# A change to a kernel

A Trainium2 kernel in raw Bass. Each change is traced through the code before it is run; then its result is given, and at the end why.

## The kernel

This version passes the check below. Parts that the changes do not touch are left out, as marked.

~~~python
from contextlib import ExitStack
import concourse.bass as bass
from concourse import mybir
F32 = mybir.dt.float32
F32R = mybir.dt.float32r
U8 = mybir.dt.uint8
U32 = mybir.dt.uint32
ALU = mybir.AluOpType
ACT = mybir.ActivationFunctionType
AX = mybir.AxisListType
P = 128
BATCH, SEQ, C = 16, 256, 128
T = BATCH * SEQ
TILES = T // P
CT = 4
CH = CT * P
NCH = T // CH
HB = 4
LN_EPS = 1e-5
LIN_EPS = 1e-15
NE = 8
NH = 16
D = C // NH
# ... lines 24 to 26 left out
BT = SEQ // P
# ... lines 28 to 30 left out
def stats_vector(v, nc, b, s, layer):
    done = s["stats"]
    n = 0
    mean, diff, var, sd, r, t = (b.ln[:, k, :] for k in range(6))
# ... lines 35 to 41 left out
    nc.vector.tensor_tensor(diff, diff, diff, ALU.mult).then_inc(done, 1)
    nc.vector.tensor_scalar(var, var, 1.0 / C, LN_EPS, ALU.mult, ALU.add).then_inc(done, 1)
    v.wait_ge(done, 6)
    nc.vector.scalar_tensor_tensor(var, diff, 0.25, var, ALU.mult, ALU.add).then_inc(s["var"], 1)
    v.wait_ge(s["sd"], 1)
    nc.vector.reciprocal(r, sd).then_inc(done, 1)
    v.wait_ge(done, 7)
    nc.vector.tensor_tensor(t, r, r, ALU.mult).then_inc(done, 1)
    v.wait_ge(done, 8)
    nc.vector.tensor_tensor(t, t, var, ALU.mult).then_inc(done, 1)
    v.wait_ge(done, 9)
    nc.vector.tensor_scalar(t, t, -0.5, 1.5, ALU.mult, ALU.add).then_inc(done, 1)
    v.wait_ge(done, 10)
    nc.vector.tensor_tensor(r, r, t, ALU.mult).then_inc(done, 1)
# ... lines 56 to 59 left out
def normalise(nc, b, out, tile):
    return nc.vector.tensor_scalar(out, b.x[:, tile, :], b.ln[:, 0, tile], b.ln[:, 4, tile],
                                   ALU.subtract, ALU.mult)
# ... lines 63 to 65 left out
FFN_XT, FFN_Y, FFN_YT = 4, 5, 6
def ffn_tensor(pe, nc, b, s):
    bank = b.banks
    def turn_x(c):
        pe.wait_ge(s["xn_ready"], c + 1)
        if not (isinstance(c, int) and c == 0):
            pe.wait_ge(s["x_split"], c)
        for j in range(CT):
            mm = pe.transpose(bank[:, FFN_XT, P * j:P * j + P], b.xn[:, j, :], b.ident[:, :])
        mm.then_inc(s["xt_full"], 1)
    def first(c):
        pe.wait_ge(s["x_split"], c + 1)
# ... lines 78 to 83 left out
    def middle(c, m):
        for k in range(HB):
# ... lines 86 to 89 left out
            mm = pe.matmul(bank[:, m, :], w, b.h_lo[:, k, :], start=False, stop=k == HB - 1)
        mm.then_inc(s["z_full"], 1)
    def last(c):
        pe.wait_ge(s["y_copied"], c + 1)
        for k in range(HB):
            pe.wait_ge(s["z_split"], 8 * c + 5 + k)
            pe.matmul(bank[:, FFN_Y, :], b.k2[:, k, :], b.g_hi[:, k, :], start=k == 0, stop=False)
            mm = pe.matmul(bank[:, FFN_Y, :], b.k2[:, k, :], b.g_lo[:, k, :], start=False, stop=k == HB - 1)
        mm.then_inc(s["y_full"], 1)
    def turn_y(c):
        pe.wait_ge(s["y_copied"], c + 2)
        pe.wait_ge(s["x_added"], c + 1)
        for j in range(CT):
            mm = pe.transpose(bank[:, FFN_YT, P * j:P * j + P], b.y[:, P * j:P * j + P], b.ident[:, :])
        mm.then_inc(s["yt_full"], 1)
# ... lines 105 to 125 left out
def ffn_scalar(act, nc, b, s):
    bank = b.banks
    stats_scalar(act, nc, b, s)
    act.sem_inc(s["y_copied"], 1)
    def x_hi(c):
        act.wait_ge(s["xt_full"], c + 1)
        nc.scalar.copy(b.xh[:, :], bank[:, FFN_XT, :]).then_inc(s["x_hi"], 1)
# ... lines 133 to 135 left out
    def y_copy(c):
        act.wait_ge(s["y_full"], c + 1)
# ... lines 138 to 158 left out
def ffn_vector(v, nc, b, s, layer):
    bank = b.banks
    stats_vector(v, nc, b, s, layer)
    v.sem_inc(s["x_added"], 1)
    def xn(c):
        if not (isinstance(c, int) and c == 0):
            v.wait_ge(s["xt_full"], c)
        for j in range(CT):
            ins = normalise(nc, b, b.xn[:, j, :], bass.ds(c * CT + j, 1))
        ins.then_inc(s["xn_ready"], 1)
    def x_lo(c):
        v.wait_ge(s["x_hi"], c + 1)
        nc.vector.tensor_tensor(b.xl[:, :], bank[:, FFN_XT, :], b.xh[:, :].bitcast(F32),
                                ALU.subtract).then_inc(s["x_split"], 1)
    def relu_lo(n, m, hi, lo):
        v.wait_ge(s["z_hi"], n + 1)
        nc.vector.scalar_tensor_tensor(lo[:, m, :], bank[:, m, :], 0.0, hi[:, m, :].bitcast(F32),
                                       ALU.max, ALU.subtract).then_inc(s["z_split"], 1)
    def add(c):
        v.wait_ge(s["yt_full"], c + 1)
        xs = b.xc[:, bass.ds(c, 1), :]
        nc.vector.tensor_tensor(xs, xs, bank[:, FFN_YT:FFN_YT + 1, :], ALU.add).then_inc(s["x_added"], 1)
        v.wait_ge(s["x_added"], c + 2)
        for j in range(CT):
            nc.vector.bn_stats(b.bn[:, bass.ds(c * CT + j, 1), :], b.x[:, bass.ds(c * CT + j, 1), :]).then_inc(b.bn_done, 1)
# ... lines 184 to 201 left out
            relu_lo(8 * i + 16 + m, m, b.h_hi, b.h_lo)
    relu_lo(8 * NCH - 4, 0, b.g_hi, b.g_lo)
    add(NCH - 2)
    for m in range(1, HB):
# ... lines 206 to 221 stand in the diff
                t = 2 * half + j
# ... lines 223 to 229 stand in the diff
                t = 2 * e + j
# ... lines 231 to 252 stand in the diff
    with act.Fori(0, NCH) as c:
        act.wait_ge(s["xt_full"], c + 1)
        nc.scalar.copy(b.xT[:, :], bank[:, LIN_XT, :]).then_inc(s["xt_ready"], 1)
        for half in range(2):
            act.wait_ge(s["kv_full"], 2 * c + half + 1)
            nc.scalar.activation(b.kv[:, 2 * half:2 * half + 2, 0:256],
                                 bank[:, LIN_KV + half, :].rearrange("p (t f) -> p t f", t=2),
# ... lines 260 to 310 stand in the diff
        sp.dma_start(b.w1_raw[:, :], b.W1[bass.ds(e, 1), :, :].rearrange("o c h -> (o c) h")).then_inc(s["weights_in"], 16)
        sp.dma_start(b.w2_raw[:, :, :],
                     b.W2[bass.ds(e, 1), :, :].rearrange("o (k p) c -> p (o k) c", p=P)).then_inc(s["weights_in"], 16)
def moe_gpsimd(pool, nc, b, s):
    w2 = b.w2_raw[:, :, :].rearrange("p k c -> p (k c)")
    def split(e, half, part):
        raw, w_hi, w_lo = ((b.w1_raw[:, :], b.w1h[:, half, :], b.w1l[:, half, :]) if part % 2 == 0 else
                           (w2, b.w2h[:, half, :], b.w2l[:, half, :]))
        if part < 2:
            nc.gpsimd.tensor_copy(w_hi, raw).then_inc(s["weights_hi"], 1)
        else:
            pool.wait_ge(s["weights_hi"], 2 * e + part - 1)
            nc.gpsimd.tensor_tensor(w_lo, raw, w_hi.bitcast(F32), ALU.subtract).then_inc(s["weights_split"], 1)
    def hi(n):
        pool.wait_ge(s["z_gelu"], HB * n + HI_GPSIMD + 1 + HB)
        pool.wait_ge(s["h_used"], HB * n + HI_GPSIMD + 1)
        pool.sem_inc(s["passed"], 1)
        nc.gpsimd.tensor_copy(b.h_hi[:, HI_GPSIMD, :], b.h_raw[:, HI_GPSIMD, :]).then_inc(s["hi_gpsimd"], 1)
    def expert(e, half):
        hi(NCH * e)
        pool.wait_ge(s["weights_in"], 32 * (e + 1) + 32)
        pool.wait_ge(s["h_used"], HB * NCH * e + HB)
        pool.sem_inc(s["passed"], 1)
# ... lines 334 to 338 left out
    pool.sem_inc(s["weights_split"], 2)
    pool.wait_ge(s["weights_in"], 32)
# ... lines 341 to 343 left out
    with pool.Fori(0, NE // 2 - 1) as pair:
        expert(2 * pair + 1, 1)
        expert(2 * pair + 2, 0)
    with pool.Fori(0, NCH) as c:
        hi(NCH * (NE - 1) + c)
def moe_tensor(pe, nc, b, s):
    bank = b.banks
# ... lines 351 to 368 stand in the diff
        xh, xl = b.xh_all[:, bass.ds(c * CH, CH)], b.xl_all[:, bass.ds(c * CH, CH)]
        pe.matmul(bank[:, m, :], wh, xh, start=True, stop=False)
        pe.matmul(bank[:, m, :], wl, xh, start=False, stop=False)
        pe.matmul(bank[:, m, :], wh, xl, start=False, stop=True).then_inc(s["z_full"], 1)
    def second(n, parity, m, half):
        y = bank[:, MOE_Y[parity], :]
# ... lines 375 to 381 left out
    def turn_y(n, parity):
        pe.wait_ge(s["y_copied"], n + 1 + 2)
        pe.wait_ge(s["x_added"], n + 1)
        for j in range(CT):
            mm = pe.transpose(bank[:, MOE_YT[parity], P * j:P * j + P], b.y[:, P * j:P * j + P], b.ident[:, :])
        mm.then_inc(s["yt_full"], 1)
    def step(e, c, parity, half, edge=None):
# ... lines 389 to 391 left out
        for m in range(HB):
# ... lines 393 to 396 left out
            second(n, parity, m, half)
            if m == 1 and edge != "start":
                turn_y(n - 1, 1 - parity)
    def expert(e, half, start=False, last=False):
        step(e, 0, 0, half, "start" if start else None)
        step(e, 1, 1, half)
        with pe.Fori(1, NCH // 2 - 1) as i:
            step(e, 2 * i, 0, half)
# ... lines 405 to 411 stand in the diff
    expert(0, 0, start=True)
    with pe.Fori(0, NE // 2 - 1) as pair:
        expert(2 * pair + 1, 1)
        expert(2 * pair + 2, 0)
    expert(NE - 1, 1, last=True)
    turn_y(NE * NCH - 1, 1)
def moe_scalar(act, nc, b, s):
    bank = b.banks
# ... lines 420 to 432 stand in the diff
        act.sem_inc(s["passed"], 1)
        nc.scalar.activation(b.h_raw[:, m, :], bank[:, m, :], ACT.Gelu,
                             bias=b.b1[:, bass.ds(4 * e + m, 1)]).then_inc(s["z_gelu"], 1)
    def hi(n, m):
        act.wait_ge(s["z_gelu"], HB * n + m + 1 + HB)
        act.wait_ge(s["h_used"], HB * n + m + 1)
        act.sem_inc(s["passed"], 1)
        nc.scalar.copy(b.h_hi[:, m, :], b.h_raw[:, m, :]).then_inc(s["hi_scalar"], 1)
# ... lines 441 to 447 left out
    def y_copy(n, e, parity):
        act.wait_ge(s["h_used"], HB * n + HB + HB)
        act.wait_ge(s["yt_full"], n + 1)
        act.sem_inc(s["passed"], 1)
        nc.scalar.activation(b.y[:, :], bank[:, MOE_Y[parity], :], ACT.Identity,
                             bias=b.b2[:, bass.ds(e, 1)]).then_inc(s["y_copied"], 1)
    def expert(e, last=False):
        with act.Fori(0, NCH // 2 - 1) as i:
            for parity in range(2):
                n = NCH * e + 2 * i + parity
                blocks(n + 1, e)
                y_copy(n, e, parity)
        blocks(NCH * e + NCH - 1, e)
        y_copy(NCH * e + NCH - 2, e, 0)
        if not last:
            blocks(NCH * e + NCH, e + 1)
        y_copy(NCH * e + NCH - 1, e, 1)
    blocks(0, 0)
# ... lines 466 to 486 stand in the diff
                                b.br[:, None, :].to_broadcast([P, CT, NE]), ALU.add).then_inc(s["lg_ready"], 1)
        v.wait_ge(s["lg_ready"], c + 2)
        v.sem_inc(s["passed"], 1)
# ... lines 490 to 528 stand in the diff
        elif m == HI_VECTOR:
            v.wait_ge(s["hi_vector"], n + 1)
        else:
            v.wait_ge(s["hi_gpsimd"], n + 1)
        nc.vector.tensor_tensor(b.h_lo[:, m, :], b.h_raw[:, m, :], b.h_hi[:, m, :].bitcast(F32),
                                ALU.subtract).then_inc(s["h_split"], 1)
    def hi(n):
        v.wait_ge(s["z_gelu"], HB * n + HI_VECTOR + 1 + HB)
        v.wait_ge(s["h_used"], HB * n + HI_VECTOR + 1)
        v.sem_inc(s["passed"], 1)
        nc.vector.tensor_copy(b.h_hi[:, HI_VECTOR, :], b.h_raw[:, HI_VECTOR, :]).then_inc(s["hi_vector"], 1)
    def add(n, e, c, parity):
        v.wait_ge(s["yt_full"], n + 2)
        v.wait_ge(s["x_added"], n + 2)
        for j in range(CT):
            xs = b.x[:, bass.ds(c * CT + j, 1), :]
            ins = nc.vector.scalar_tensor_tensor(xs, bank[:, MOE_YT[parity]:MOE_YT[parity] + 1, P * j:P * j + P],
# ... lines 546 to 551 stand in the diff
        if e is not None:
            add(n - 1, e, c, parity)
        hi(n + 1)
        lo(n + 1, 2)
        lo(n + 1, 3)
    def expert(e, previous):
# ... lines 558 to 560 left out
        with v.Fori(0, NCH // 2 - 1) as i:
            step(n + 2 * i + 2, e, 2 * i + 1, 1)
            step(n + 2 * i + 3, e, 2 * i + 2, 0)
    lo(0, 0)
    lo(0, 1)
# ... lines 566 to 571 stand in the diff
    n = NCH * (NE - 1)
    step(n, NE - 2, NCH - 1, 1)
    step(n + 1, NE - 1, 0, 0)
    with v.Fori(0, NCH // 2 - 2) as i:
        step(n + 2 * i + 2, NE - 1, 2 * i + 1, 1)
        step(n + 2 * i + 3, NE - 1, 2 * i + 2, 0)
# ... lines 578 to 586 stand in the diff
S_BANK, ST_BANK, PV_BANK = 0, 2, 6
QK = 96
S_SLOTS, ST_SLOTS, PV_SLOTS = 2, 2, 2
P_SLOTS = 6
def maxima(kind, g):
    return [("max", kind, g, h, t) for h in range(4 if kind in ("rec", "rnext") else 2) for t in range(BT)]
def step_order(own, mid, rec, prep, fin):
    kinds = (["own"] if own else []) + (["rec"] if rec else [])
# ... lines 595 to 661 left out
    before, last = pairs[-2], pairs[-1]
# ... lines 663 to 688 left out
    def add(self, key, k=1):
        self.n[key] = self.n.get(key, 0) + k
# ... lines 691 to 721 left out
STAGES = ("own", "mid", "rec", "fin", "prep")
def walk(k, stages, body, e=0):
    own, mid, rec, fin, prep = (name in stages for name in STAGES)
    k.own, k.mid, k.rec, k.fin, k.prep = own, mid, rec, fin, prep
# ... lines 726 to 730 left out
        k.add(name, int(name in stages))
# ... lines 732 to 737 left out
    before = dict(k.n)
# ... lines 739 to 756 left out
def att_tensor(pe, nc, b, s):
    bank = b.banks
# ... lines 759 to 765 left out
    def body(what, kind, g, u, t, e):
# ... lines 767 to 791 left out
        elif what == "turn":
            pe.wait_ge(s["shift_cols"], k.mark["shift_" + kind] + 1)
            cols = b.m_rec if kind in ("rec", "rnext") else b.m_own
            for j in range(BT):
                mm = pe.transpose(bank[:, st, tiles[j]], cols[:, j, 32 * g:32 * g + P].bitcast(F32), b.ident[:, :])
# ... lines 797 to 800 left out
        elif what == "unit":
# ... lines 802 to 805 left out
            for n in range(4):
# ... lines 807 to 812 left out
                mm = pe.matmul(bank[:, st + n // 2, SEQ * (n % 2):SEQ * (n % 2) + SEQ], lhs, rhs,
# ... lines 814 to 816 left out
        elif what == "pv":
# ... lines 818 to 822 left out
            for j in range(4):
# ... lines 824 to 826 left out
                mm = pe.matmul(bank[32 * j:32 * j + 32, pv_bank, 0:SEQ], val, b.p[:, first + j // 2, at:at + SEQ],
# ... lines 828 to 830 left out
        elif what == "flip":
            pe.wait_ge(s["pv_saved"], k.at("flip") + 1)
            for j in range(BT):
                mm = pe.transpose(bank[:, pv_bank, SEQ + P * j:SEQ + P * j + P],
# ... lines 835 to 839 left out
        elif what == "past":
            for n in range(PAST * BT):
                out = bank[:, st, P * n:P * n + P]
                pe.matmul(out, b.pastT[:, P * n:P * n + P], b.wrv[:, :], start=True, stop=False)
                mm = pe.matmul(out, b.ones[0:1, 0:P], b.brv[0:1, :], start=False, stop=True)
# ... lines 845 to 854 left out
        elif what == "prep" and kind == "x":
            pe.wait_ge(s["xn_ready"], k.at("prep") + 1)
            for j in range(BT):
                mm = pe.transpose(bank[:, st, tiles[j]], b.xn[:, j, :], b.ident[:, :])
            mm.then_inc(s["st_full"], 1)
            k.mark["xT"] = k.at("st")
        elif what == "prep" and kind == "v":
            for j in range(BT):
                mm = pe.matmul(bank[:, st, tiles[j]], b.xT[:, tiles[j]], b.wv[:, :], start=True, stop=True)
            mm.then_inc(s["st_full"], 1)
        elif what == "own" and kind == "ctx":
            pe.wait_ge(s["normed"], k.mark["flip_own"] + 1 + PV_SLOTS)
            for j in range(BT):
                mm = pe.transpose(bank[:, st, tiles[j]], b.ctx[:, j, :], b.ident[:, :])
# ... lines 869 to 873 left out
        elif what == "fin" and kind == "ctx":
            pe.wait_ge(s["normed"], k.mark["flip_start"] + PV_SLOTS)
            for j in range(BT):
                mm = pe.transpose(bank[:, st, tiles[j]], b.rctx[:, j, :], b.ident[:, :])
# ... lines 878 to 889 left out
def att_scalar(act, nc, b, s):
    bank = b.banks
# ... lines 892 to 944 left out
    nc.scalar.copy(b.k_own[QK:P, :, :], b.sel[QK:P, 0:NH, None].to_broadcast([32, NH, SEQ])).then_inc(s["sel_ready"], 1)
# ... lines 946 to 948 left out
def att_gpsimd(pool, nc, b, s):
    pool.wait_ge(b.loaded["att"], 16 * b.n_loads["att"])
    k = Counts()
    def body(what, kind, g, u, t, e):
        if what == "keep":
            if k.fin:
                pool.wait_ge(s["mix"], 3 * k.at("fin") + 3)
            if k.rec:
                pool.wait_ge(s["kept"], k.at("mid"))
                pool.sem_inc(s["passed"], 1)
                nc.gpsimd.tensor_copy(b.out_older[:, :], b.out_kept[:, :]).then_inc(s["kept_older"], 1)
                pool.wait_ge(s["kept_older"], k.at("rec") + 1)
            if k.mid:
                pool.wait_ge(s["st_free"], k.mark["out"] + 1 + ST_SLOTS)
                pool.sem_inc(s["passed"], 1)
# ... lines 964 to 966 left out
        elif kind == "k":
            pool.wait_ge(s["s_free"], k.at("s") + 1 + S_SLOTS)
            pool.sem_inc(s["passed"], 1)
            for h in range(4):
                out = b.k_rec[0:QK, 4 * g + h, :] if what == "past" else b.k_own[0:QK, 4 * g + h, :]
                width = PAST * SEQ if what == "past" else SEQ
                ins = nc.gpsimd.tensor_scalar(out, b.k_parts[0:QK, g, 0:width].bitcast(F32), b.headmask[0:QK, h:h + 1],
                                              1.0, ALU.mult, ALU.mult)
            ins.then_inc(s["masked"], 1)
    run_prologue(k, body)
    run_steps(pool, k, body)
def att_vector(v, nc, b, s, layer):
    bank = b.banks
    stats_vector(v, nc, b, s, layer)
    v.sem_inc(s["s_free"], S_SLOTS)
    v.sem_inc(s["normed"], PV_SLOTS)
    v.wait_ge(b.loaded["att"], 16 * b.n_loads["att"])
    nc.vector.tensor_copy(b.k_rec[QK:P, :, :].rearrange("p h (a n) -> p (h a) n", a=PAST),
                          b.sel[QK:P, NH:NH + NH * PAST, None].to_broadcast([32, NH * PAST, SEQ])).then_inc(s["sel_ready"], 1)
    nc.vector.tensor_scalar(b.bg[:, :], b.bg[:, :], 0.5, None, ALU.mult).then_inc(s["half_bg"], 1)
    k = Counts()
    def xn(entry):
        for j in range(BT):
            ins = normalise(nc, b, b.xn[:, j, :], bass.ds(entry * BT + j, 1))
        ins.then_inc(s["xn_ready"], 1)
    xn(0)
    def body(what, kind, g, u, t, e):
# ... lines 994 to 1000 left out
        elif what == "shift":
# ... lines 1002 to 1007 left out
            nc.vector.tensor_tensor(lo, mx[:, :, :], hi.bitcast(F32), ALU.subtract).then_inc(s["shift_cols"], 1)
        elif what == "norm":
            xn(e + 1)
        elif kind in ("k", "q", "rq"):
# ... lines 1012 to 1017 left out
            nc.vector.scalar_tensor_tensor(part, src[rows, 0:width], bias[rows, g:g + 1], part.bitcast(F32),
                                           ALU.add, ALU.subtract).then_inc(s["s_free"], 1)
        elif what == "flip":
# ... lines 1021 to 1024 left out
            inv = b.inv[:, slot, :, :]
            nc.vector.reciprocal(inv[:, :, :, None], acc[:, :, :, D:D + 1]).then_inc(s["inv"], 1)
            v.wait_ge(s["inv"], n + 1)
            ctx = b.ctx if kind == "own" else b.rctx
            out = ctx[:, :, 32 * g:32 * g + 32].rearrange("p j (h d) -> p j h d", d=D)
            inv = inv[:, :, :, None].to_broadcast([P, BT, 4, D])
            if kind == "own" or u == 0:
                nc.vector.tensor_tensor(out, acc[:, :, :, 0:D], inv, ALU.mult).then_inc(s["normed"], 1)
            else:
                nc.vector.tensor_tensor(b.rec_tmp[:, :, :, :], acc[:, :, :, 0:D], inv, ALU.mult).then_inc(s["scaled"], 1)
# ... lines 1035 to 1038 left out
        elif what == "fin" and kind == "gate":
# ... lines 1040 to 1042 left out
            nc.vector.tensor_tensor(b.mixd[:, :], b.rcT[:, :], b.out_older[:, :], ALU.subtract).then_inc(s["mix"], 1)
            v.wait_ge(s["mix"], n + 1)
            v.wait_ge(s["st_free"], k.at("st") + 1 + ST_SLOTS)
            nc.vector.scalar_tensor_tensor(b.mixd[:, :], b.th[:, :], 1.0, b.mixd[:, :],
                                           ALU.add, ALU.mult).then_inc(s["mix"], 1)
            v.wait_ge(s["mix"], n + 2)
            nc.vector.scalar_tensor_tensor(b.mixd[:, :], b.mixd[:, :], 0.5, b.out_older[:, :],
                                           ALU.mult, ALU.add).then_inc(s["mix"], 1)
        elif what == "fin" and kind == "mix":
            v.wait_ge(s["s_full"], k.at("s") + 1)
            tile = (e - 3) * BT + g
            xs = b.x[:, bass.ds(tile, 1), :]
            nc.vector.tensor_tensor(xs, xs, src[:, None, 0:P], ALU.add).then_inc(s["s_free"], 1)
            v.wait_ge(s["s_free"], k.at("s") + 1 + S_SLOTS)
            nc.vector.bn_stats(b.bn[:, bass.ds(tile, 1), :], xs).then_inc(b.bn_done, 1)
    run_prologue(k, body)
    run_steps(v, k, body)
def macaron(nc, a, out):
    with ExitStack() as ctx:
        def sb(name, shape, dt=F32):
            return ctx.enter_context(nc.sbuf_tensor(name, shape, dt))
        def sems(prefix, names):
            return {n: ctx.enter_context(nc.semaphore(f"{prefix}_{n}")) for n in names}
# ... lines 1066 to 1071 left out
        b.xn = sb("xn", [P, CT, C])
        b.xT = sb("xT", [P, CH])
        b.bn = sb("bn", [P, TILES, 6])
        b.ln = sb("ln", [P, 6, TILES])
        b.ident = sb("ident", [P, P])
        b.ones = sb("ones", [1, P])
# ... lines 1078 to 1082 left out
        b.xh_all, b.xl_all = wide[:, 0:T], wide[:, T:2 * T]
# ... lines 1084 to 1086 left out
        b.xl = sb("xl", [P, CH], F32R)
        b.k0u = sb("k0u", [P, 2, 512], U8)
        b.k1u = sb("k1u", [P, HB, 512], U8)
        b.k2u = sb("k2u", [P, HB, C], U8)
        b.k0f = b.y
        b.k0 = sb("k0", [P, 512], F32R)
        b.k1 = sb("k1", [P, HB, 512], F32R)
        b.k2 = sb("k2", [P, HB, C], F32R)
        b.sc = sb("sc", [P, 16])
        b.ffn_scale = b.sc[:, 15:16]
# ... lines 1097 to 1103 stand in the diff
        b.kv = work[:, 0:3 * CH].rearrange("p (t n) -> p t n", t=CT)
        b.kvm = work[:, 3 * CH:4 * CH].rearrange("p (e n) -> p e n", e=2)
        b.rec, b.ratio, b.qT = (work[:, n * CH:(n + 1) * CH] for n in (4, 5, 6))
        b.wr = sb("wr", [P, NE])
        b.br = sb("br", [P, NE])
        b.b1 = sb("b1", [P, NE * HB])
        b.b2 = sb("b2", [P, NE])
        b.iota8 = sb("iota8", [P, NE])
        b.w1_raw = sb("w1_raw", [P, 512])
        b.w2_raw = sb("w2_raw", [P, HB, C])
        b.w1h, b.w1l, b.w2h, b.w2l = (sb(n, [P, 2, 512], F32R) for n in ("w1h", "w1l", "w2h", "w2l"))
# ... lines 1115 to 1123 stand in the diff
        b.bq, b.bk, b.brq, b.brk = (sb(n, [QK, NG]) for n in ("bq", "bk", "brq", "brk"))
        b.wv, b.wrv, b.wo = (sb(n, [P, C]) for n in ("wv", "wrv", "wo"))
        b.wg = sb("wg", [P, 2, C])
        b.brv = sb("brv", [1, C])
        b.bv, b.bo, b.bg = (sb(n, [P, 1]) for n in ("bv", "bo", "bg"))
# ... lines 1129 to 1140 left out
        b.inv = sb("inv", [P, 2, BT, 4])
        b.rec_tmp = sb("rec_tmp", [P, BT, 4, D])
        b.ctx, b.rctx = sb("ctx", [P, BT, C]), sb("rctx", [P, BT, C])
        b.outT = sb("outT", [P, SEQ])
        b.out_kept, b.out_older = b.wkv0[:, :], b.blockmask[:, :]
        b.th, b.mixd, b.ctxT = b.y[:, 0:SEQ], b.y[:, SEQ:2 * SEQ], b.xT[:, SEQ:2 * SEQ]
        b.rcT = b.xn[:, BT:2 * BT, :].rearrange("p j f -> p (j f)")
        loads = {
            "ffn": [(b.k0u[:, :, :], a["L0_ffn_k0"].rearrange("(h p) n -> p h n", p=P)),
                    (b.k1u[:, :, :], a["L0_ffn_k1"].rearrange("(k p) n -> p k n", p=P)),
# ... lines 1151 to 1157 stand in the diff
            "att": [(b.wq[:, :, :], a["wq_rep"]), (b.wk[:, :, :], a["wk_rep"]), (b.wrq[:, :, :], a["wrq_rep"]),
                    (b.wrk[:, :, :], a["wrk_rep"]), (b.bq[:, :], a["bq_rep"]), (b.bk[:, :], a["bk_rep"]),
                    (b.brq[:, :], a["brq_rep"]), (b.brk[:, :], a["brk_rep"]),
                    (b.wv[:, :], a["L1_attn_Wv"]), (b.wrv[:, :], a["L1_attn_Wrv"]), (b.wo[:, :], a["L1_attn_Wo"]),
# ... lines 1162 to 1165 left out
                   + [(dst[:, :], a[n].rearrange("(p o) -> p o", o=1)) for dst, n in
                      ((b.bv, "L1_attn_bv"), (b.bo, "L1_attn_bo"), (b.bg, "L1_attn_bg"))],
        }
        b.n_loads = {name: len(group) for name, group in loads.items()}
        b.loaded = sems("loaded", loads)
        b.W1, b.W2 = a["L1_ffn_W1"], a["L1_ffn_W2"]
        x_in = [ctx.enter_context(nc.semaphore(f"x_in{c}")) for c in range(NCH)]
        b.bn_done = ctx.enter_context(nc.semaphore("bn_done"))
        x_out = ctx.enter_context(nc.semaphore("x_out"))
        setup = sems("setup", ["signs", "abs", "diff", "weights", "fills"])
        layer_sems = [sems("ffn_a", FFN_SEMS), sems("lin", LIN_SEMS), sems("ffn_b", FFN_SEMS),
                      sems("moe_a", MOE_SEMS), sems("att", ATT_SEMS), sems("moe_b", MOE_SEMS)]
        ffn_a, lin, ffn_b, moe_a, att, moe_b = layer_sems
        block = ctx.enter_context(nc.Block())
        x_dram = a["L0_attn_x"].rearrange("e (j p) f -> p (e j) f", p=P)
        out_dram = out.rearrange("e (j p) f -> p (e j) f", p=P)
        @block.sync
        def _(sp):
            for c in range(NCH):
                sp.dma_start(b.x[:, CT * c:CT * c + CT, :], x_dram[:, CT * c:CT * c + CT, :]).then_inc(x_in[c], 16)
            for name in ("lin", "moe", "att"):
                for dst, src in loads[name]:
                    sp.dma_start(dst, src).then_inc(b.loaded[name], 16)
# ... lines 1189 to 1196 stand in the diff
        def _(act):
            for dst, src in loads["ffn"]:
                act.dma_start(dst, src).then_inc(b.loaded["ffn"], 16)
            ffn_scalar(act, nc, b, ffn_a)
            lin_scalar(act, nc, b, lin)
            ffn_scalar(act, nc, b, ffn_b)
            act.wait_ge(b.loaded["moe"], 16 * b.n_loads["moe"])
            moe_scalar(act, nc, b, moe_a)
            act.wait_ge(b.loaded["att"], 16 * b.n_loads["att"])
            att_scalar(act, nc, b, att)
            moe_scalar(act, nc, b, moe_b)
        @block.gpsimd
        def _(pool):
            nc.gpsimd.memset(b.ones[:, :], 1.0).then_inc(setup["fills"], 1)
            nc.gpsimd.memset(b.kv[:, :, 2 * C:3 * C], 1.0).then_inc(setup["fills"], 1)
            nc.gpsimd.memset(b.v_own[:, :, :, D:D + 1], 1.0).then_inc(setup["fills"], 1)
            nc.gpsimd.memset(b.v_rec[:, :, :, D:D + 1], 1.0).then_inc(setup["fills"], 1)
            nc.gpsimd.memset(b.v_own[:, :, :, D + 1:VW], 0.0).then_inc(setup["fills"], 1)
# ... lines 1215 to 1220 stand in the diff
            moe_gpsimd(pool, nc, b, moe_b)
        @block.tensor
        def _(pe):
            pe.wait_ge(b.loaded["ffn"], 16 * b.n_loads["ffn"])
            pe.wait_ge(setup["weights"], 3)
            ffn_tensor(pe, nc, b, ffn_a)
            pe.wait_ge(b.loaded["lin"], 16 * b.n_loads["lin"])
            pe.wait_ge(setup["fills"], 8)
            lin_tensor(pe, nc, b, lin)
            ffn_tensor(pe, nc, b, ffn_b)
            pe.wait_ge(b.loaded["moe"], 16 * b.n_loads["moe"])
# ... lines 1232 to 1235 left out
        def _(v):
            v.wait_ge(b.loaded["ffn"], 16 * b.n_loads["ffn"])
# ... lines 1238 to 1242 left out
            nc.vector.tensor_tensor(sign, pos, neg, ALU.subtract).then_inc(setup["signs"], 1)
            v.wait_ge(setup["signs"], 3)
            nc.vector.tensor_scalar(twice, sign, 2.0, None, ALU.mult).then_inc(setup["signs"], 1)
            nc.vector.tensor_scalar(minus, sign, -1.0, None, ALU.mult).then_inc(setup["signs"], 1)
            nc.vector.tensor_tensor(b.sc[:, 13:15], s01, sign, ALU.mult).then_inc(setup["abs"], 1)
            nc.vector.tensor_tensor(b.k0f[:, :], b.k0u[:, 0, :], b.k0u[:, 1, :], ALU.subtract).then_inc(setup["diff"], 1)
            v.wait_ge(setup["signs"], 5)
            v.wait_ge(setup["abs"], 1)
            nc.vector.scalar_tensor_tensor(b.sc[:, 13:14], b.sc[:, 13:14], 2.0, b.sc[:, 14:15],
                                           ALU.mult, ALU.mult).then_inc(setup["abs"], 1)
            v.wait_ge(setup["abs"], 2)
            nc.vector.tensor_tensor(b.ffn_scale, b.sc[:, 13:14], b.sc[:, 2:3], ALU.mult).then_inc(setup["abs"], 1)
            v.wait_ge(setup["diff"], 1)
            nc.vector.tensor_scalar(b.k0[:, :], b.k0f[:, :], twice[:, 0:1], None, ALU.mult).then_inc(setup["weights"], 1)
            nc.vector.tensor_scalar(b.k1[:, :, :], b.k1u[:, :, :], twice[:, 1:2], minus[:, 1:2],
                                    ALU.mult, ALU.add).then_inc(setup["weights"], 1)
            nc.vector.tensor_scalar(b.k2[:, :, :], b.k2u[:, :, :], 2.0, -1.0, ALU.mult, ALU.add).then_inc(setup["weights"], 1)
            v.wait_ge(setup["abs"], 3)
            for c in range(NCH):
                v.wait_ge(x_in[c], 16)
                for t in range(CT * c, CT * c + CT):
                    nc.vector.bn_stats(b.bn[:, t, :], b.x[:, t, :]).then_inc(b.bn_done, 1)
            ffn_vector(v, nc, b, ffn_a, 0)
            v.wait_ge(b.loaded["lin"], 16 * b.n_loads["lin"])
# ... lines 1267 to 1276 stand in the diff
    from concourse.bass_utils import run_bass_kernel_spmd
    def grouped(w):
        w = np.asarray(w).reshape(C, NG, 32)
        return np.concatenate([w, w, w], axis=2)
    def grouped_bias(v):
        v = np.asarray(v).reshape(NG, 32).T
# ... lines 1283 to 1294 stand in the diff
    arrays["past_t"] = given["L1_attn_past_states"].reshape(PAST * SEQ, C).T
    for name, w, bias in (("q", "Wq", "bq"), ("k", "Wk", "bk"), ("rq", "Wrq", "brq"), ("rk", "Wrk", "brk")):
        arrays[f"w{name}_rep"] = grouped(given["L1_attn_" + w])
        arrays[f"b{name}_rep"] = grouped_bias(given["L1_attn_" + bias])
    f = np.arange(P)
    arrays["ident"] = np.eye(P, dtype=np.float32)
    mask = (f[:, None] // 4 == f[None, :] // 4).astype(np.float32)
    arrays["blockmask"] = np.concatenate([mask, mask], axis=1)
    arrays["iota8"] = np.tile(np.arange(NE, dtype=np.float32), (P, 1))
# ... lines 1304 to 1322 left out
~~~

## The check

Each version is built for the chip and then run in the instruction-level simulator with its race detector on. The run must end, and the outputs must be finite and agree with the reference within bounds. A version can fail by a data race, a semaphore race, a deadlock, NaN or inf, wrong values, a read of memory that it has not written, or a refusal by the build. The simulator fills memory that was never written with NaN and refuses most reads of bytes that still belong to an earlier tile.

## Change 1, to the kernel above

~~~diff
--- before.py
+++ after.py
@@ -206,16 +206,18 @@
         relu_lo(8 * NCH - 4 + m, m, b.g_hi, b.g_lo)
     add(NCH - 1)
 LIN_SEMS = STATS_SEMS + ["xn_ready", "xt_full", "xt_ready", "q_full", "q_ready", "kv_full", "kv_ready",
-                         "sum_full", "sum_ready", "ratio_full", "den", "inv", "ratio_ready", "y_full", "x_added"]
+                         "sum_full", "sum_ready", "ratio_full", "den", "inv", "ratio_ready", "y_full", "biased",
+                         "x_added"]
 LIN_XT, LIN_Q, LIN_KV, LIN_SUM, LIN_NUM = 0, 1, 2, 4, 6
 def lin_tensor(pe, nc, b, s):
     bank = b.banks
-    with pe.Fori(0, NCH) as c:
+    def turn_x(c):
         pe.wait_ge(s["xn_ready"], c + 1)
         pe.wait_ge(s["x_added"], c + 1)
         for j in range(CT):
             mm = pe.transpose(bank[:, LIN_XT, P * j:P * j + P], b.xn[:, j, :], b.ident[:, :])
         mm.then_inc(s["xt_full"], 1)
+    def keys_values(c):
         pe.wait_ge(s["xt_ready"], c + 1)
         for half in range(2):
             for j in range(2):
@@ -223,7 +225,9 @@
                 mm = pe.matmul(bank[:, LIN_KV + half, 256 * j:256 * j + 256], b.xT[:, P * t:P * t + P],
                                b.wkv0[:, :], start=True, stop=True)
             mm.then_inc(s["kv_full"], 1)
+    def queries():
         pe.matmul(bank[:, LIN_Q, :], b.wq0[:, :], b.xT[:, :], start=True, stop=True).then_inc(s["q_full"], 1)
+    def sums(c):
         for e in range(2):
             pe.wait_ge(s["kv_ready"], 2 * c + e + 1)
             for j in range(2):
@@ -231,22 +235,39 @@
                 mm = pe.matmul(bank[:, LIN_SUM + e, 0:256], b.kv[:, t, 0:P], b.kv[:, t, P:3 * P],
                                start=j == 0, stop=j == 1)
             mm.then_inc(s["sum_full"], 1)
+    def attend(c):
         pe.wait_ge(s["q_ready"], c + 1)
         for e in range(2):
             pe.wait_ge(s["sum_ready"], 2 * c + e + 1)
             rhs = b.qT[:, SEQ * e:SEQ * e + SEQ]
             pe.matmul(bank[:, LIN_NUM + e, SEQ:2 * SEQ], b.kvm[:, e, P:2 * P], rhs, start=True, stop=True)
-            pe.matmul(bank[:, LIN_NUM + e, 0:SEQ], b.kvm[:, e, 0:P], rhs,
-                      start=True, stop=True).then_inc(s["ratio_full"], 1)
-        for e in range(2):
-            pe.wait_ge(s["ratio_ready"], 2 * c + e + 1)
-            for j in range(2):
-                t = 2 * e + j
-                pe.matmul(bank[:, LIN_XT, P * t:P * t + P], b.ratio[:, P * t:P * t + P], b.wp0[:, :],
-                          start=True, stop=False)
-                mm = pe.matmul(bank[:, LIN_XT, P * t:P * t + P], b.ones[0:1, 0:P], b.pb0[0:1, :],
-                               start=False, stop=True)
+            mm = pe.matmul(bank[:, LIN_NUM + e, 0:SEQ], b.kvm[:, e, 0:P], rhs, start=True, stop=True)
+        mm.then_inc(s["ratio_full"], 1)
+    def project(c):
+        pe.wait_ge(s["ratio_ready"], c + 1)
+        for t in range(CT):
+            mm = pe.matmul(bank[:, LIN_XT, P * t:P * t + P], b.ratio[:, P * t:P * t + P], b.wp0[:, :],
+                           start=True, stop=True)
         mm.then_inc(s["y_full"], 1)
+    turn_x(0)
+    keys_values(0)
+    queries()
+    turn_x(1)
+    sums(0)
+    keys_values(1)
+    attend(0)
+    queries()
+    with pe.Fori(1, NCH - 1) as c:
+        turn_x(c + 1)
+        sums(c)
+        keys_values(c + 1)
+        project(c - 1)
+        attend(c)
+        queries()
+    sums(NCH - 1)
+    project(NCH - 2)
+    attend(NCH - 1)
+    project(NCH - 1)
 def lin_scalar(act, nc, b, s):
     bank = b.banks
     stats_scalar(act, nc, b, s)
@@ -260,51 +281,65 @@
                                  ACT.Relu).then_inc(s["kv_ready"], 1)
         act.wait_ge(s["q_full"], c + 1)
         nc.scalar.activation(b.qT[:, :], bank[:, LIN_Q, :], ACT.Relu).then_inc(s["q_ready"], 1)
+def lin_gpsimd(pool, nc, b, s):
+    with pool.Fori(0, NCH) as c:
+        pool.wait_ge(s["xn_ready"], c + 1)
+        pool.sem_inc(s["passed"], 1)
+        xs = b.x[:, bass.ds(c * CT, CT), :]
+        nc.gpsimd.tensor_tensor(xs, xs, b.pb0[:, None, :].to_broadcast([P, CT, C]), ALU.add).then_inc(s["biased"], 1)
 def lin_vector(v, nc, b, s, layer):
     bank = b.banks
     stats_vector(v, nc, b, s, layer)
-    v.sem_inc(s["x_added"], 1)
-    for j in range(CT):
-        ins = normalise(nc, b, b.xn[:, j, :], bass.ds(j, 1))
-    ins.then_inc(s["xn_ready"], 1)
-    def attend(c):
+    v.sem_inc(s["x_added"], 2)
+    def xn(c):
+        if not (isinstance(c, int) and c == 0):
+            v.wait_ge(s["xt_full"], c)
+        for j in range(CT):
+            ins = normalise(nc, b, b.xn[:, j, :], bass.ds(c * CT + j, 1))
+        ins.then_inc(s["xn_ready"], 1)
+    def mask(c):
         for e in range(2):
             v.wait_ge(s["sum_full"], 2 * c + e + 1)
             nc.vector.tensor_tensor(b.kvm[:, e, :], bank[:, LIN_SUM + e, 0:256], b.blockmask[:, :],
                                     ALU.mult).then_inc(s["sum_ready"], 1)
-        for e in range(2):
-            v.wait_ge(s["ratio_full"], 2 * c + e + 1)
-            sl = slice(SEQ * e, SEQ * e + SEQ)
-            nc.vector.tensor_scalar(b.rec[:, sl], bank[:, LIN_NUM + e, SEQ:2 * SEQ], LIN_EPS, None, ALU.add).then_inc(s["den"], 1)
-            v.wait_ge(s["den"], 2 * c + e + 1)
-            nc.vector.reciprocal(b.rec[:, sl], b.rec[:, sl]).then_inc(s["inv"], 1)
-            v.wait_ge(s["inv"], 2 * c + e + 1)
-            nc.vector.tensor_tensor(b.ratio[:, sl], bank[:, LIN_NUM + e, 0:SEQ], b.rec[:, sl],
-                                    ALU.mult).then_inc(s["ratio_ready"], 1)
+    def divide(c):
+        v.wait_ge(s["ratio_full"], c + 1)
+        rec, ratio = (t.rearrange("p (e n) -> p e n", e=2) for t in (b.rec, b.ratio))
+        nc.vector.tensor_scalar(rec, bank[:, LIN_NUM:LIN_NUM + 2, SEQ:2 * SEQ], LIN_EPS, None, ALU.add).then_inc(s["den"], 1)
+        v.wait_ge(s["den"], c + 1)
+        nc.vector.reciprocal(rec, rec).then_inc(s["inv"], 1)
+        v.wait_ge(s["inv"], c + 1)
+        nc.vector.tensor_tensor(ratio, bank[:, LIN_NUM:LIN_NUM + 2, 0:SEQ], rec, ALU.mult).then_inc(s["ratio_ready"], 1)
     def add(c):
         v.wait_ge(s["y_full"], c + 1)
+        v.wait_ge(s["biased"], c + 1)
         xs = b.xc[:, bass.ds(c, 1), :]
         nc.vector.tensor_tensor(xs, xs, bank[:, LIN_XT:LIN_XT + 1, :], ALU.add).then_inc(s["x_added"], 1)
-        v.wait_ge(s["x_added"], c + 2)
+        v.wait_ge(s["x_added"], c + 3)
         for j in range(CT):
             nc.vector.bn_stats(b.bn[:, bass.ds(c * CT + j, 1), :], b.x[:, bass.ds(c * CT + j, 1), :]).then_inc(b.bn_done, 1)
-    with v.Fori(0, NCH - 1) as c:
-        v.wait_ge(s["xt_full"], c + 1)
-        for j in range(CT):
-            ins = normalise(nc, b, b.xn[:, j, :], bass.ds((c + 1) * CT + j, 1))
-        ins.then_inc(s["xn_ready"], 1)
-        attend(c)
-        add(c)
-    attend(NCH - 1)
+    xn(0)
+    xn(1)
+    mask(0)
+    divide(0)
+    xn(2)
+    with v.Fori(1, NCH - 2) as c:
+        mask(c)
+        add(c - 1)
+        divide(c)
+        xn(c + 2)
+    for c in (NCH - 2, NCH - 1):
+        mask(c)
+        add(c - 1)
+        divide(c)
     add(NCH - 1)
 MOE_SEMS = STATS_SEMS + ["xn_ready", "xt_full", "xt_ready", "x_hi", "x_split", "lg_full", "lg_ready", "rt",
-                         "rt_diff", "rt_exp", "rt_top", "rt_idx", "rt_w2", "w_ready", "weights_in", "weights_hi",
+                         "rt_diff", "rt_exp", "rt_top", "rt_idx", "rt_place", "weights_in", "weights_hi",
                          "weights_split", "z_full", "z_gelu", "hi_scalar", "hi_vector", "hi_gpsimd", "h_split",
                          "h_used", "y_copied", "yt_full", "x_added"]
-MOE_XT, MOE_LG = 6, 7
+MOE_XT, MOE_LG = (6, 5), 7
 MOE_Y, MOE_YT = (4, 6), (5, 7)
 HI_SCALAR, HI_VECTOR, HI_GPSIMD = (0, 1), 2, 3
-RT_STEPS = 8
 def moe_sync(sp, nc, b, s):
     with sp.Fori(0, NE) as e:
         sp.wait_ge(s["weights_split"], 2 * e + 2)
@@ -351,18 +386,27 @@
     pe.sem_inc(s["h_used"], HB)
     pe.sem_inc(s["lg_full"], 1)
     pe.sem_inc(s["yt_full"], 1)
-    with pe.Fori(0, NCH) as c:
+    def turn_x(c, parity):
         pe.wait_ge(s["xn_ready"], c + 1)
         pe.wait_ge(s["x_split"], c + 1)
         for j in range(CT):
-            mm = pe.transpose(bank[:, MOE_XT, P * j:P * j + P], b.xn[:, j, :], b.ident[:, :])
+            mm = pe.transpose(bank[:, MOE_XT[parity], P * j:P * j + P], b.xn[:, j, :], b.ident[:, :])
         mm.then_inc(s["xt_full"], 1)
+    def logits(c):
         pe.wait_ge(s["xt_ready"], c + 1)
         pe.wait_ge(s["lg_ready"], c + 1)
         for j in range(CT):
             mm = pe.matmul(bank[:, MOE_LG, NE * j:NE * j + NE], b.xT[:, P * j:P * j + P], b.wr[:, :],
                            start=True, stop=True)
         mm.then_inc(s["lg_full"], 1)
+    turn_x(0, 0)
+    with pe.Fori(0, NCH // 2 - 1) as i:
+        for parity in range(2):
+            turn_x(2 * i + parity + 1, 1 - parity)
+            logits(2 * i + parity)
+    turn_x(NCH - 1, 1)
+    logits(NCH - 2)
+    logits(NCH - 1)
     def first(n, c, m, half):
         pe.wait_ge(s["z_gelu"], HB * n + m + 1)
         wh, wl = b.w1h[:, half, P * m:P * m + P], b.w1l[:, half, P * m:P * m + P]
@@ -405,7 +449,7 @@
             step(e, 2 * i + 1, 1, half)
         step(e, NCH - 2, 0, half)
         step(e, NCH - 1, 1, half, "last" if last else "next expert")
-    pe.wait_ge(s["x_split"], NCH + 1)
+    pe.wait_ge(s["x_split"], NCH + 2)
     pe.wait_ge(s["weights_split"], 4)
     for m in range(HB):
         first(0, 0, m, 0)
@@ -420,13 +464,15 @@
     stats_scalar(act, nc, b, s)
     act.sem_inc(s["z_gelu"], HB)
     act.sem_inc(s["y_copied"], 2)
-    with act.Fori(0, NCH) as c:
-        act.wait_ge(s["xt_full"], c + 1)
-        act.wait_ge(s["lg_full"], c + 1)
-        nc.scalar.copy(b.xT[:, :], bank[:, MOE_XT, :]).then_inc(s["xt_ready"], 1)
-        nc.scalar.copy(b.xh_all[:, bass.ds(c * CH, CH)], bank[:, MOE_XT, :]).then_inc(s["x_hi"], 1)
-        act.wait_ge(s["rt_diff"], c + 1)
-        nc.scalar.activation(b.rt[:, 1, :], b.rt[:, 0, :], ACT.Exp).then_inc(s["rt_exp"], 1)
+    with act.Fori(0, NCH // 2) as i:
+        for parity in range(2):
+            c = 2 * i + parity
+            act.wait_ge(s["xt_full"], c + 1)
+            act.wait_ge(s["lg_full"], c + 1)
+            nc.scalar.copy(b.xT[:, :], bank[:, MOE_XT[parity], :]).then_inc(s["xt_ready"], 1)
+            nc.scalar.copy(b.xh_all[:, bass.ds(c * CH, CH)], bank[:, MOE_XT[parity], :]).then_inc(s["x_hi"], 1)
+    act.wait_ge(s["rt_diff"], NCH)
+    nc.scalar.activation(b.rt[:, 1, :], b.rt[:, 0, :], ACT.Exp).then_inc(s["rt_exp"], 1)
     def gelu(n, e, m):
         act.wait_ge(s["z_full"], HB * n + m + 1)
         act.wait_ge(s["h_split"], HB * n + m + 1)
@@ -466,21 +512,22 @@
     with act.Fori(0, NE - 1) as e:
         expert(e)
     expert(NE - 1, last=True)
-def moe_vector(v, nc, b, s, layer):
+def moe_vector(v, nc, b, s, layer, stats):
     bank = b.banks
     stats_vector(v, nc, b, s, layer)
     v.sem_inc(s["h_split"], HB)
     v.sem_inc(s["x_added"], 2)
-    for name in ("x_split", "lg_ready"):
-        v.sem_inc(s[name], 1)
-    for j in range(CT):
-        ins = normalise(nc, b, b.xn[:, j, :], bass.ds(j, 1))
-    ins.then_inc(s["xn_ready"], 1)
-    steps = s["rt"]
-    diff, ex, w1, w2 = (b.rt[:, k, :] for k in range(4))
-    def route(c):
+    v.sem_inc(s["x_split"], 2)
+    v.sem_inc(s["lg_ready"], 1)
+    def xn(c):
+        if not (isinstance(c, int) and c == 0):
+            v.wait_ge(s["xt_full"], c)
+        for j in range(CT):
+            ins = normalise(nc, b, b.xn[:, j, :], bass.ds(c * CT + j, 1))
+        ins.then_inc(s["xn_ready"], 1)
+    def choose(c, parity):
         v.wait_ge(s["x_hi"], c + 1)
-        nc.vector.tensor_tensor(b.xl_all[:, bass.ds(c * CH, CH)], bank[:, MOE_XT, :],
+        nc.vector.tensor_tensor(b.xl_all[:, bass.ds(c * CH, CH)], bank[:, MOE_XT[parity], :],
                                 b.xh_all[:, bass.ds(c * CH, CH)].bitcast(F32), ALU.subtract).then_inc(s["x_split"], 1)
         v.wait_ge(s["lg_full"], c + 2)
         nc.vector.tensor_tensor(b.lg[:, :, :], bank[:, MOE_LG, 0:CT * NE].rearrange("p (j e) -> p j e", e=NE),
@@ -490,39 +537,45 @@
         for j in range(CT):
             nc.vector.max(b.top[:, j, :], b.lg[:, j, :]).then_inc(s["rt_top"], 1)
         v.wait_ge(s["rt_top"], CT * c + CT)
-        nc.vector.tensor_tensor(diff, b.top[:, :, 1], b.top[:, :, 0], ALU.subtract).then_inc(s["rt_diff"], 1)
+        nc.vector.tensor_tensor(b.rt[:, 0, bass.ds(c * CT, CT)], b.top[:, :, 1], b.top[:, :, 0],
+                                ALU.subtract).then_inc(s["rt_diff"], 1)
         for j in range(CT):
             nc.vector.max_index(b.idx[:, j, :], b.top[:, j, :], b.lg[:, j, :]).then_inc(s["rt_idx"], 1)
         v.wait_ge(s["rt_idx"], CT * c + CT)
-        nc.vector.tensor_copy(b.idxf[:, :, :], b.idx[:, :, 0:2]).then_inc(steps, 1)
-        v.wait_ge(s["rt_exp"], c + 1)
+        nc.vector.tensor_copy(b.idxf[:, bass.ds(c * CT, CT), :], b.idx[:, :, 0:2]).then_inc(s["rt_place"], 1)
+    def weigh():
+        steps = s["rt"]
+        ex, w1, w2 = (b.rt[:, k, :] for k in range(1, 4))
+        all_experts = [P, TILES, NE]
+        iota = b.iota8[:, None, :].to_broadcast(all_experts)
+        v.wait_ge(s["rt_place"], NCH)
+        for k in range(2):
+            nc.vector.tensor_tensor(b.oh[:, k, :, :], iota, b.idxf[:, :, k:k + 1].to_broadcast(all_experts),
+                                    ALU.is_equal).then_inc(steps, 1)
+        v.wait_ge(s["rt_exp"], 1)
         nc.vector.tensor_scalar(w1, ex, 1.0, None, ALU.add).then_inc(steps, 1)
-        v.wait_ge(steps, RT_STEPS * c + 2)
+        v.wait_ge(steps, 3)
         nc.vector.reciprocal(w1, w1).then_inc(steps, 1)
-        iota = b.iota8[:, None, :].to_broadcast([P, CT, NE])
-        for k in range(2):
-            nc.vector.tensor_tensor(b.oh[:, k, :, :], iota, b.idxf[:, :, k:k + 1].to_broadcast([P, CT, NE]),
-                                    ALU.is_equal).then_inc(steps, 1)
-        v.wait_ge(steps, RT_STEPS * c + 3)
+        v.wait_ge(steps, 4)
         nc.vector.tensor_scalar(w1, w1, 0.5, None, ALU.mult).then_inc(steps, 1)
-        v.wait_ge(steps, RT_STEPS * c + 6)
+        v.wait_ge(steps, 5)
         nc.vector.tensor_tensor(w2, w1, ex, ALU.mult).then_inc(steps, 1)
-        nc.vector.tensor_tensor(b.oh[:, 0, :, :], b.oh[:, 0, :, :], w1[:, :, None].to_broadcast([P, CT, NE]),
+        nc.vector.tensor_tensor(b.oh[:, 0, :, :], b.oh[:, 0, :, :], w1[:, :, None].to_broadcast(all_experts),
                                 ALU.mult).then_inc(steps, 1)
-        v.wait_ge(steps, RT_STEPS * c + 8)
-        nc.vector.tensor_tensor(b.oh[:, 1, :, :], b.oh[:, 1, :, :], w2[:, :, None].to_broadcast([P, CT, NE]),
-                                ALU.mult).then_inc(s["rt_w2"], 1)
-        v.wait_ge(s["rt_w2"], c + 1)
-        nc.vector.tensor_tensor(b.wf[:, bass.ds(c * CT, CT), :], b.oh[:, 0, :, :], b.oh[:, 1, :, :],
-                                ALU.add).then_inc(s["w_ready"], 1)
-    with v.Fori(0, NCH - 1) as c:
-        v.wait_ge(s["xt_full"], c + 1)
-        for j in range(CT):
-            ins = normalise(nc, b, b.xn[:, j, :], bass.ds((c + 1) * CT + j, 1))
-        ins.then_inc(s["xn_ready"], 1)
-        route(c)
-    route(NCH - 1)
-    v.wait_ge(s["w_ready"], NCH)
+        v.wait_ge(steps, 7)
+        nc.vector.tensor_tensor(b.oh[:, 1, :, :], b.oh[:, 1, :, :], w2[:, :, None].to_broadcast(all_experts),
+                                ALU.mult).then_inc(steps, 1)
+        v.wait_ge(steps, 8)
+        nc.vector.tensor_tensor(b.wf[:, :, :], b.oh[:, 0, :, :], b.oh[:, 1, :, :], ALU.add).then_inc(steps, 1)
+        v.wait_ge(steps, 9)
+    xn(0)
+    xn(1)
+    with v.Fori(0, NCH // 2 - 1) as i:
+        for parity in range(2):
+            choose(2 * i + parity, parity)
+            xn(2 * i + parity + 2)
+    choose(NCH - 2, 0)
+    choose(NCH - 1, 1)
     def lo(n, m):
         if m in HI_SCALAR:
             v.wait_ge(s["hi_scalar"], 2 * n + m + 1)
@@ -546,6 +599,11 @@
                                                  b.wfe[:, bass.ds(c * CT * NE + j * NE + e, 1)], xs,
                                                  ALU.mult, ALU.add)
         ins.then_inc(s["x_added"], 1)
+        if stats and isinstance(e, int) and e == NE - 1:
+            v.wait_ge(s["x_added"], n + 3)
+            for j in range(CT):
+                nc.vector.bn_stats(b.bn[:, bass.ds(c * CT + j, 1), :],
+                                   b.x[:, bass.ds(c * CT + j, 1), :]).then_inc(b.bn_done, 1)
     def step(n, e, c, parity):
         lo(n + 1, 0)
         lo(n + 1, 1)
@@ -566,6 +624,7 @@
     hi(0)
     lo(0, 2)
     lo(0, 3)
+    weigh()
     expert(0, None)
     with v.Fori(0, NE - 2) as e:
         expert(e + 1, e)
@@ -578,9 +637,6 @@
     step(n + NCH - 2, NE - 1, NCH - 3, 1)
     add(NE * NCH - 2, NE - 1, NCH - 2, 0)
     add(NE * NCH - 1, NE - 1, NCH - 1, 1)
-    v.wait_ge(s["x_added"], NE * NCH + 2)
-    with v.Fori(0, TILES) as t:
-        nc.vector.bn_stats(b.bn[:, bass.ds(t, 1), :], b.x[:, bass.ds(t, 1), :]).then_inc(b.bn_done, 1)
 ATT_SEMS = STATS_SEMS + ["xn_ready", "sel_ready", "s_full", "s_hi", "s_free", "st_full", "st_free", "masked",
                          "shift_hi", "shift_cols", "pv_done", "pv_saved", "flipped", "inv", "scaled", "normed",
                          "half_bg", "kept", "kept_older", "mix"]
@@ -1097,7 +1153,7 @@
         b.wq0 = sb("wq0", [P, C])
         b.wkv0 = sb("wkv0", [P, 2 * C])
         b.wp0 = sb("wp0", [P, C])
-        b.pb0 = sb("pb0", [1, C])
+        b.pb0 = sb("pb0", [P, C])
         b.blockmask = sb("blockmask", [P, 2 * C])
         work = sb("work", [P, P_SLOTS * 4 * SEQ])
         b.h_raw = work[:, P_SLOTS * 4 * SEQ - HB * CH:].rearrange("p (k n) -> p k n", n=CH)
@@ -1115,9 +1171,9 @@
         b.lg = sb("lg", [P, CT, NE])
         b.top = sb("top", [P, CT, 8])
         b.idx = sb("idx", [P, CT, 8], U32)
-        b.idxf = sb("idxf", [P, CT, 2])
-        b.rt = sb("rt", [P, 4, CT])
-        b.oh = sb("oh", [P, 2, CT, NE])
+        b.idxf = sb("idxf", [P, TILES, 2])
+        b.rt = sb("rt", [P, 4, TILES])
+        b.oh = work[:, 0:2 * TILES * NE].rearrange("p (k t e) -> p k t e", k=2, e=NE)
         b.wfe = sb("wfe", [P, TILES * NE])
         b.wf = b.wfe[:, :].rearrange("p (t e) -> p t e", e=NE)
         b.wq, b.wk, b.wrq, b.wrk = (sb(n, [P, NG, QK]) for n in ("wq", "wk", "wrq", "wrk"))
@@ -1151,7 +1207,7 @@
                     (b.k2u[:, :, :], a["L0_ffn_k2"].rearrange("(k p) n -> p k n", p=P)),
                     (b.sc[:, 0:3], a["s_cols"]), (b.ident[:, :], a["ident"])],
             "lin": [(b.wq0[:, :], a["wqkv0_t"][:, 0:C]), (b.wkv0[:, :], a["wqkv0_t"][:, C:3 * C]),
-                    (b.wp0[:, :], a["wproj0_t"]), (b.pb0[:, :], a["L0_attn_proj_bias"].rearrange("(o f) -> o f", o=1)),
+                    (b.wp0[:, :], a["wproj0_t"]), (b.pb0[:, :], a["pb_rows"]),
                     (b.blockmask[:, :], a["blockmask"])],
             "moe": [(b.wr[:, :], a["L1_ffn_Wr"]), (b.br[:, :], a["br_rows"]),
                     (b.b1[:, :], a["b1_t"]), (b.b2[:, :], a["b2_t"]), (b.iota8[:, :], a["iota8"])],
@@ -1189,8 +1245,8 @@
             moe_sync(sp, nc, b, moe_a)
             sp.wait_ge(moe_a["weights_split"], 2 * NE + 2)
             moe_sync(sp, nc, b, moe_b)
-            sp.wait_ge(moe_b["x_added"], NE * NCH + 2)
             for c in range(NCH):
+                sp.wait_ge(moe_b["x_added"], NCH * (NE - 1) + c + 1 + 2)
                 sp.dma_start(out_dram[:, CT * c:CT * c + CT, :], b.x[:, CT * c:CT * c + CT, :]).then_inc(x_out, 16)
             sp.wait_ge(x_out, 16 * NCH)
         @block.scalar
@@ -1215,6 +1271,8 @@
             nc.gpsimd.memset(b.v_rec[:, :, :, D + 1:VW], 0.0).then_inc(setup["fills"], 1)
             nc.gpsimd.memset(b.m_own[:, :, :].bitcast(F32), 0.0).then_inc(setup["fills"], 1)
             nc.gpsimd.memset(b.m_rec[:, :, :].bitcast(F32), 0.0).then_inc(setup["fills"], 1)
+            pool.wait_ge(b.loaded["lin"], 16 * b.n_loads["lin"])
+            lin_gpsimd(pool, nc, b, lin)
             moe_gpsimd(pool, nc, b, moe_a)
             att_gpsimd(pool, nc, b, att)
             pool.wait_ge(moe_b["var"], 1)
@@ -1267,10 +1325,10 @@
             lin_vector(v, nc, b, lin, 1)
             ffn_vector(v, nc, b, ffn_b, 2)
             v.wait_ge(b.loaded["moe"], 16 * b.n_loads["moe"])
-            moe_vector(v, nc, b, moe_a, 3)
+            moe_vector(v, nc, b, moe_a, 3, stats=True)
             v.wait_ge(setup["fills"], 8)
             att_vector(v, nc, b, att, 4)
-            moe_vector(v, nc, b, moe_b, 5)
+            moe_vector(v, nc, b, moe_b, 5, stats=False)
 def kernel(**inputs):
     import numpy as np
     import concourse.bacc as bacc
@@ -1283,12 +1341,13 @@
         return np.concatenate([v, v, v], axis=0)
     given = {n: np.asarray(v) for n, v in inputs.items()}
     arrays = {n: given[n] for n in (
-        "L0_attn_x", "L0_attn_proj_bias", "L0_ffn_k0", "L0_ffn_k1", "L0_ffn_k2", "L1_attn_Wv", "L1_attn_bv",
+        "L0_attn_x", "L0_ffn_k0", "L0_ffn_k1", "L0_ffn_k2", "L1_attn_Wv", "L1_attn_bv",
         "L1_attn_Wo", "L1_attn_bo", "L1_attn_Wrv", "L1_attn_brv", "L1_attn_Wg", "L1_attn_bg", "L1_ffn_Wr",
         "L1_ffn_W1", "L1_ffn_W2")}
     arrays["wqkv0_t"] = given["L0_attn_qkv_weight"].T
     arrays["wproj0_t"] = given["L0_attn_proj_weight"].T
     arrays["s_cols"] = np.tile(np.stack([given["L0_ffn_s0"], given["L0_ffn_s1"], given["L0_ffn_s2"]]).reshape(1, 3), (P, 1))
+    arrays["pb_rows"] = np.tile(given["L0_attn_proj_bias"], (P, 1))
     arrays["br_rows"] = np.tile(given["L1_ffn_br"], (P, 1))
     arrays["b1_t"] = given["L1_ffn_b1"].reshape(NE * HB, P).T
     arrays["b2_t"] = given["L1_ffn_b2"].T
~~~

### Trace

1. Hunks in order.
- LIN_SEMS gains "biased".
- lin_tensor is split into turn_x, keys_values, queries, sums, attend and project, and pipelined one chunk ahead; project no longer adds the bias. Banks 0 to 7 are used as before.
- lin_gpsimd is new: it adds b.pb0 to b.x.
- lin_vector: x_added seed 1 becomes 2, add waits c + 3; xn, mask, divide and add are reordered, with xn two chunks ahead.
- MOE_SEMS: rt_w2 and w_ready go, rt_place comes; MOE_XT is a pair (6, 5); RT_STEPS goes.
- moe_tensor: turn_x/logits with parity; the later wait becomes NCH + 2.
- moe_scalar: parity copies, one Exp over all tiles.
- moe_vector: choose per chunk, one weigh, bn_stats inside add for the last expert; the tail loop goes.
- Buffers: pb0 [P, C]; idxf and rt over TILES; oh becomes a view of work[:, 0:512].
- moe_sync tail: output waits per chunk. The gpsimd block calls lin_gpsimd. Host: pb_rows.

2. New names. "passed" is used by lin_gpsimd, yet LIN_SEMS does not print it. MOE_SEMS and ATT_SEMS do not print it either, while unchanged code uses s["passed"] with both. All three lists share STATS_SEMS, so it must stand there. "biased" is in LIN_SEMS, and pb_rows is made on the host as a [P, C] tile that matches b.pb0.

3. Bias add on b.x. Does GpSimd write chunk c while VectorE still normalises it? `pool.wait_ge(s["xn_ready"], c + 1)` comes before the write, and xn_ready is incremented by the fourth normalise on a strict FIFO engine. The later VectorE add has `v.wait_ge(s["biased"], c + 1)`. All operands are SBUF, which GpSimd may touch. b.pb0 is covered by the wait on loaded "lin". This closes.

4. lin PE prologue, chunk 0. turn_x(0) waits xn_ready >= 1 and x_added >= 1; the seed gives 2, so it runs and fills bank 0. ScalarE copies to xT, xt_ready = 1. keys_values(0) fills banks 2 and 3, kv_full = 2. queries() fills bank 1, q_full = 1. ScalarE drains both: kv_ready = 2, q_ready = 1.

5. Prologue, chunk 1. turn_x(1) waits xn_ready >= 2 and x_added >= 2. VectorE runs xn(0), then xn(1) after xt_full >= 1, so xn_ready reaches 2; x_added is 2 from the seed. Bank 0 is free because keys_values(0) already waited xt_ready >= 1. sums(0) waits kv_ready 1 and 2, giving sum_full = 2. keys_values(1) waits xt_ready >= 2; ScalarE overwrites xT only after its wait on q_full >= 1, so the readers of chunk 0 are done. Banks 2 and 3 were drained, as sums(0) waited on kv_ready.

6. attend(0) waits q_ready >= 1 and sum_ready 1, 2, which mask(0) on VectorE supplies. ratio_full becomes 1. queries() then gives q_full = 2. VectorE's divide(0) sees ratio_full >= 1, passes den, inv, and gives ratio_ready = 1. xn(2) waits xt_full >= 2, which holds, and gives xn_ready = 3.

7. First trip of the PE loop, c = 1. It begins with `turn_x(c + 1)`, so turn_x(2). Its two waits are `pe.wait_ge(s["xn_ready"], c + 1)`, that is 3, met by xn(2), and `pe.wait_ge(s["x_added"], c + 1)`, that is 3. Who brings x_added to 3? The seed is `v.sem_inc(s["x_added"], 2)`, and the only other printed increment of this dictionary's x_added is in lin_vector's add. So 3 needs add(0).

8. When does add(0) run? VectorE's first trip, c = 1, is mask(1), add(0), divide(1), xn(3). mask(1) waits `v.wait_ge(s["sum_full"], 2 * c + e + 1)`, that is 3 for e = 0. The third sum_full comes from sums(1), which PE issues in trip c = 1 after turn_x(2). So VectorE halts at mask(1), before add(0). Even past that, add(0) waits y_full >= 1, which comes from `project(c - 1)` in the same PE trip, again after turn_x(2).

9. Can PE pass the wait? The wait is an instruction in PE's own stream, and sums(1) and project(0) come after it. Nothing else increments sum_full or y_full. So PE waits for add(0), VectorE waits for sums(1), and sums(1) stands behind PE's wait. ScalarE is waiting on xt_full >= 3 at the same time; GpSimd has done its three bias adds and waits on xn_ready >= 4. Every engine in the layer stands still.

10. Could the count be misread? add's own wait `v.wait_ge(s["x_added"], c + 3)` gives 3 after add(0), consistent with seed 2. Before the change, turn_x(c) came after the projection of chunk c - 1 in PE order, with seed 1 and wait c + 1, so add(c - 1) could always be reached. Now turn_x(c + 1) in trip c comes before project(c - 1), while x_added >= c + 2 means add(c - 1) has finished. Middle trip c = 4 asks for 6, which is add(3), needing project(3) of the same trip. The cycle is structural, in every trip, and independent of timing. Lines 56 to 59 of stats_vector are left out; they belong to shared statistics code, which also runs for layers whose dictionaries need not hold x_added (att has none), so they cannot increment it.

11. Remaining places, briefly. In the MoE router, turn_x waits x_split >= c + 1 with seed 2: turn_x(2) needs 3, from choose(0), and choose(0) needs logits(0), which PE issues before turn_x(2). That closes. Banks 6 and 5 alternate; the NCH + 2 wait covers all eight choose calls. oh takes work columns 0 to 511, while h_raw starts at 6144 - 2048 = 4096, so they are apart. weigh ends with a wait for 9, and its increments number 2 + 1 + 1 + 1 + 2 + 1 + 1 = 9. The per-chunk output wait for chunk c is 7 * 8 + c + 3, which is the count after add(56 + c). These close.

12. Space. pb0 grows in partitions only, and a tensor of one partition already reserves its bytes on all. idxf adds 224 bytes, rt 448, oh gives 256 back; the growth is small.

13. Weighing. No race was found before the stall: the ffn layer ahead is untouched, and steps 3 to 6 close. The stall at turn_x(2) is certain on every schedule and comes early in the second layer. The forecast is a deadlock on lin's x_added.

Verdict before the run: it deadlocks (chance of passing: 3 in 100).

### Result

The version deadlocked.

~~~text
DeadlockException: Deadlock detected!
simulate(): machine quiescent with 15 timeline(s) still parked — deadlock:
  Core 0: DVE waits for PE, PE waits for DVE.
  The program has branches, so an instruction said to be still to come may never run.
  Core 0: DVE is stuck at I-9993 (TensorTensor, kernel.py:303): lin_sum_full (Sem145) is 2 and must be >= 3. PE I-3478 (Matmult, kernel.py:235) would add 1, but comes 6 instructions after I-3468, where PE is stuck; 3 more instructions would add to it.
  Core 0: PE is stuck at I-3468 (Matmult, kernel.py:218): lin_x_added (Sem153) is 2 and must be >= 3. DVE I-10000 (TensorTensor, kernel.py:317) would add 1, but comes 5 instructions after I-9993, where DVE is stuck; 3 more instructions would add to it.
  Core 0: SP is stuck at I-14357 (FusedRegOps, just b
~~~

## Trying a fix

Steps 7 to 10 found it: PE stands in turn_x(2) with lin_x_added 2 below 3, DVE in mask(1) with lin_sum_full 2 below 3. Bank 0 needs only add(c - 3) finished before turn_x(c). Seed 3 supplies that and keeps every wait positive; add's own wait must rise too.

~~~diff
--- before.py
+++ after.py
@@ -291,5 +291,5 @@
     bank = b.banks
     stats_vector(v, nc, b, s, layer)
-    v.sem_inc(s["x_added"], 2)
+    v.sem_inc(s["x_added"], 3)
     def xn(c):
         if not (isinstance(c, int) and c == 0):
@@ -316,5 +316,5 @@
         xs = b.xc[:, bass.ds(c, 1), :]
         nc.vector.tensor_tensor(xs, xs, bank[:, LIN_XT:LIN_XT + 1, :], ALU.add).then_inc(s["x_added"], 1)
-        v.wait_ge(s["x_added"], c + 3)
+        v.wait_ge(s["x_added"], c + 4)
         for j in range(CT):
             nc.vector.bn_stats(b.bn[:, bass.ds(c * CT + j, 1), :], b.x[:, bass.ds(c * CT + j, 1), :]).then_inc(b.bn_done, 1)
~~~

turn_x(2) passes on the seed, and turn_x(3) waits for add(0), whose project(0) stands before it on PE. project(c) waits for divide(c), which follows add(c - 1), so bank 0 is read before each overwrite. The raised wait in add still covers its own write before bn_stats. The main risk is a fault the stall hid, in the rewritten router or the reused work columns; their printed counts and bank turns close. Chance of passing: 85 in 100.

The patched version passed the check.

The run confirms that both of lin's stuck waits now close and that the router, weighing and output hunks behind them pass together; none was tested alone, and the patched version was not run on a chip. The patch cures the fault: turn_x(c + 1) in trip c still waits for add(c - 2), the reader of the last projection in bank 0. It gives up no overlap and drops no part of the change, and the printed code shows no other place to mend.

## Why change 1 failed

A wait holds every later instruction on its queue, so it must not ask for a count that depends on one of them. The code and the message bear this out.

Before the change, PE issued the transpose of chunk c after the projection of chunk c - 1, so with seed 1 the same wait could always be met. The Trainium skill's page on debugging hangs lists unsatisfiable semaphore waits as a cause, so a chip would hang too (not run).

The trace in hindsight. Steps 7 to 9 decided it, and they hold. Step 2's placing of "passed" in STATS_SEMS rests on a left-out line, though the program built and ran. Step 11 is loose in one place: choose(0) increments x_split after its wait on x_hi and before its wait for logits(0), so turn_x(2)'s wait on x_split needs less than the step says, and its conclusion holds. Step 11's checks of the router and the output waits were not reached by the failing run; the patched version leaves those lines alone and passed the same check, which does not settle them for a chip.

To carry over. When a loop is software-pipelined so that a stage runs a chunk earlier on its queue, recompute each wait that releases a bank or buffer: the seed plus the increments that need nothing later on that queue must meet the count asked for. Ask for the readers of the last write to it already issued on the queue, and for nothing that depends on a later instruction there.
